# A change to a kernel

A Trainium2 kernel in raw Bass. Each change is traced through the code before it is run; then its result is given, and at the end why.

## The inputs

From the reference program:

~~~python
kernel_name = 'mk_perceiver_d1_seqx_r4_670a15'
~~~

The reference program's inputs, by name, type and shape:

~~~text
x: float32 [4, 256, 256]
ctx_1024: float32 [4, 4096, 256]
L0_xattn_w1_w: float32 [256, 256]
L0_xattn_w1_b: float32 [256]
L0_xattn_w2_w: float32 [256, 512]
L0_xattn_w2_b: float32 [256]
L0_attn_q_w: float32 [256, 256]
L0_attn_q_b: float32 [256]
L0_attn_k_w: float32 [256, 256]
L0_attn_k_b: float32 [256]
L0_attn_v_w: float32 [256, 256]
L0_attn_v_b: float32 [256]
L0_attn_o_w: float32 [256, 256]
L0_attn_o_b: float32 [256]
L0_ffn_gate_w: float32 [8, 256]
L0_ffn_wg: float32 [8, 1024, 256]
L0_ffn_wu: float32 [8, 1024, 256]
L0_ffn_wd: float32 [8, 256, 1024]
~~~

## The kernel

This version passes the check below. Parts that the changes do not touch are left out, as marked.

~~~python
import concourse.bass as bass
from concourse import mybir
from contextlib import ExitStack
F32 = mybir.dt.float32
F32R = mybir.dt.float32r
I32 = mybir.dt.int32
ALU = mybir.AluOpType
ACT = mybir.ActivationFunctionType
X_AXIS = mybir.AxisListType.X
P = 128
BATCH, NTOK, D = 4, 256, 256
KEYS = 4096
TOK = BATCH * NTOK
TILES = TOK // P
TPB = NTOK // P
DUOS = TILES // 2
DC = D // P
KT = KEYS // P
BANK = 512
TPG = BANK // P
CHUNKS = KEYS // BANK
PIECES = KEYS // BANK
PAIR = 2
PAIRS = KT // PAIR
HEADS, DH, WIN = 16, 16, 64
HPC = P // DH
SEEN = [P, P + WIN]
KEY0 = [0, P - WIN]
UNITS = [(t, hc) for t in range(2) for hc in range(DC)]
GROUPS = [HPC * (t + 1) // 4 for t, _ in UNITS]
GROUP0 = [sum(GROUPS[:u]) for u in range(len(UNITS))]
E, INNER, TOPK = 8, 1024, 2
IC = INNER // P
# ... lines 34 to 36 left out
SLOT_TILES = (TOK * TOPK + E * (P - 1)) // P
SLOTS = SLOT_TILES * P
ROW = D + 2
# ... lines 40 to 50 left out
def perceiver(nc, x, ctx, w1_w, w1_b, w2_w, w2_b, q_w, q_b, k_w, k_b, v_w, v_b, o_w, o_b,
              gate_w, wg, wu, wd, out):
    stack = ExitStack()
    with stack:
        def sb(name, cols, dt=F32):
            return stack.enter_context(nc.sbuf_tensor(name, [P, cols], dt))
        def sem(name):
            return stack.enter_context(nc.semaphore(name))
        wt_dram = nc.dram_tensor("turned_weights", [E, P, NMAT * MAT], F32).ap()
        xg_dram = nc.dram_tensor("rows_by_expert", [SLOTS, ROW], F32).ap()
# ... lines 61 to 75 left out
        xn_f, xnT_f, w1T_f, w1_nat, w2_nat, q_nat, k_nat, v_nat, o_nat = cut(
            region_s, [TILES * D, DC * TOK, DC * D, DC * D, DC * 2 * D, DC * D, DC * D, DC * D, DC * D])
        xn = xn_f.rearrange("p (t d) -> p t d", t=TILES)
        xnT = xnT_f.rearrange("p (c n) -> p c n", c=DC)
        w1T = w1T_f.rearrange("p (c n) -> p c n", c=DC)
        qT_f, kT_f, v_f, x2nT_f, sl0, sl1, sl2, sl3 = cut(region_a, [DC * TOK] * 4 + [HPC * P] * 2 + [HPC * NTOK] * 2)
        qT, kT, x2nT = [r.rearrange("p (c n) -> p c n", c=DC) for r in (qT_f, kT_f, x2nT_f)]
# ... lines 83 to 94 left out
        rows = [r.rearrange("p (t d) -> p t d", t=TILES) for r in (rows0, rows1)]
# ... lines 96 to 104 left out
        bfT_t = sb("bfT", DC * TOK)
        bfT = bfT_t[:, :].rearrange("p (c n) -> p c n", c=DC)
# ... lines 107 to 117 left out
        qwT = sb("qwT", DC * D)[:, :].rearrange("p (c n) -> p c n", c=DC)
        kwT = sb("kwT", DC * D)[:, :].rearrange("p (c n) -> p c n", c=DC)
        vwT = sb("vwT", DC * D)[:, :].rearrange("p (c n) -> p c n", c=DC)
        owT = sb("owT", DC * D)[:, :].rearrange("p (c n) -> p c n", c=DC)
        gwT = sb("gwT", DC * E)[:, :].rearrange("p (c e) -> p c e", c=DC)
        ident = sb("ident", P)
        no_row = sb("no_row", ROW)
# ... lines 125 to 130 left out
        qbc = sb("qb_cols", DC)
        kbc = sb("kb_cols", DC)
# ... lines 133 to 150 left out
        above_f, ties_f, cmp23_f = cut(region_w[:, 4 * MAT - 2048:4 * MAT], [TILES * E * E] * 2 + [SLOT_TILES * (E - 1)])
# ... lines 152 to 156 left out
        nth = [sb(f"choice{n}", TILES * E)[:, :].rearrange("p (t e) -> p t e", t=TILES) for n in range(TOPK)]
# ... lines 158 to 161 left out
        picked = [sb(f"picked{n}", TILES * E)[:, :].rearrange("p (t e) -> p t e", t=TILES) for n in range(TOPK)]
        psel = [sb(f"prob{n}", TILES) for n in range(TOPK)]
# ... lines 164 to 166 left out
        slotf = [sb(f"slotf{n}", TILES) for n in range(TOPK)]
        slot = [sb(f"slot{n}", TILES, I32) for n in range(TOPK)]
        before = sb("chosen_before", TILES * E)[:, :].rearrange("p (t e) -> p t e", t=TILES)
# ... lines 170 to 174 left out
        tileno = sb("tile_numbers", SLOT_TILES)
        owner_f = sb("owner_f", SLOT_TILES)
        owner = sb("owner", SLOT_TILES, I32)
        cmp23 = cmp23_f.rearrange("p (j e) -> p j e", j=SLOT_TILES)
        psum = stack.enter_context(nc.psum_tensor("psum", [P, 8 * BANK], F32))
        bank = [psum[:, n * BANK:(n + 1) * BANK] for n in range(8)]
        consts = sem("consts")
        pool_step = sem("pool_step")
        x_loaded = [sem(f"x_loaded{s}") for s in range(DUOS)]
        w1_loaded, w2_loaded, small_loaded, biases_loaded = sem("w1_loaded"), sem("w2_loaded"), sem("small_loaded"), sem("biases_loaded")
        zero_stored = sem("zero_stored")
# ... lines 186 to 190 left out
        setup_done, setup_act, setup_dve = sem("setup_done"), sem("setup_act"), sem("setup_dve")
# ... lines 192 to 196 left out
        max_ready, exp_done = sem("max_ready"), sem("exp_done")
        probs_turned, probsT_high, probsT_ready = sem("probs_turned"), sem("probsT_high"), sem("probsT_ready")
        pv_done = sem("pv_done")
# ... lines 200 to 206 stand in the diff
        inv_ready, normed = sem("inv_ready"), sem("normed")
        local_turned, localT_ready, localpv_done = sem("local_turned"), sem("localT_ready"), sem("localpv_done")
        heads_ready = sem("heads_ready")
        p2c_done = sem("p2c_done")
        p3_done, p3_act, logits_out = sem("p3_done"), sem("p3_act"), sem("logits_out")
        lm_ready, gate_exp = sem("lm_ready"), sem("gate_exp_done")
        chosen_ready, counts_done, ranks_done = sem("chosen_ready"), sem("counts_done"), sem("ranks_done")
# ... lines 214 to 220 stand in the diff
        xg_turned, xgT_high, xgT_ready = sem("xg_turned"), sem("xgT_high"), sem("xgT_ready")
        high_ready, low_ready = sem("high_ready"), sem("low_ready")
# ... lines 223 to 232 left out
        small = [(w1_nat.rearrange("p (c n) -> p c n", c=DC), w1_w.rearrange("(c p) n -> p c n", p=P)),
                 (w2_nat.rearrange("p (c n) -> p c n", c=DC), w2_w.rearrange("(c p) n -> p c n", p=P)),
                 (q_nat.rearrange("p (c n) -> p c n", c=DC), q_w.rearrange("(c p) n -> p c n", p=P)),
                 (k_nat.rearrange("p (c n) -> p c n", c=DC), k_w.rearrange("(c p) n -> p c n", p=P)),
                 (v_nat.rearrange("p (c n) -> p c n", c=DC), v_w.rearrange("(c p) n -> p c n", p=P)),
                 (o_nat.rearrange("p (c n) -> p c n", c=DC), o_w.rearrange("(c p) n -> p c n", p=P))]
        biases = [(b1c[:, :], w1_b.rearrange("(c p) -> p c", p=P)),
                 (b2r[:, :], w2_b.rearrange("(a n) -> a n", a=1).broadcast_to([P, D])),
                 (vbr[:, :], v_b.rearrange("(a n) -> a n", a=1).broadcast_to([P, D])),
                 (obr[:, :], o_b.rearrange("(a n) -> a n", a=1).broadcast_to([P, D])),
# ... lines 243 to 245 left out
        biases += [(cols[:, :], b.rearrange("(c p) -> p c", p=P)) for cols, b in ((qbc, q_b), (kbc, k_b))]
# ... lines 247 to 249 left out
        def _(sp):
            for s in range(DUOS):
                sp.dma_start(xr[:, 2 * s:2 * s + 2, :], x.rearrange("b (t p) d -> p (b t) d", p=P)[:, 2 * s:2 * s + 2, :]).then_inc(x_loaded[s], 16)
            for (dst, src), loaded in zip(small, (w1_loaded, w2_loaded) + (small_loaded,) * (len(small) - 2)):
                sp.dma_start(dst, src).then_inc(loaded, 16)
            def load_ctx(b, n, quarters):
                src = ctx[bass.ds(b, 1)].rearrange("a (p t) d -> p (a t) d", p=P)
                for q in quarters:
                    t = slice(q * KT // 4, (q + 1) * KT // 4)
                    sp.dma_start(ctx_sb[n][:, t, :], src[:, t, :]).then_inc(ctx_loaded[n][q], 16)
            def load_piece(b, k):
                e = b * EPB + k // NMAT
                m = k % NMAT
                if m < 2:
                    src = (wg, wu)[m][bass.ds(e, 1)].rearrange("a (c p) n -> p (a c) n", p=P)
                    dst = w_nat[k % 2].rearrange("p (c n) -> p c n", c=IC)
                else:
                    src = wd[bass.ds(e, 1)].rearrange("a (c p) n -> p (a c) n", p=P)
                    dst = w_nat[k % 2].rearrange("p (c n) -> p c n", c=DC)
                sp.dma_start(dst, src).then_inc(w_loaded[k % 2], 16)
            def store_piece(b, k):
                e = b * EPB + k // NMAT
                m = k % NMAT
                if k == WAITING:
                    sp.wait_ge(waiting_out, b * MATGROUPS + MATGROUPS)
                else:
                    sp.wait_ge(w_out, b * GPB_ACT + (k + 1 - (k > WAITING)) * MATGROUPS + FIRST)
                sp.dma_start(wt_dram[bass.ds(e, 1), :, m * MAT:(m + 1) * MAT].rearrange("a p n -> p (a n)"),
# ... lines 278 to 281 left out
            def two_batches(i, more):
                for n in range(2):
                    b = i * 2 + n
                    for k in range(PPB):
# ... lines 286 to 290 left out
                        if k < 4 and (n == 0 or more):
                            if k == 0:
                                sp.wait_ge(pv_done, b * PAIRS + FIRST)
                            load_ctx(b + 1, 1 - n, [k])
            with sp.Fori(0, BATCH // 2 - 1) as i:
                two_batches(i, True)
            two_batches(BATCH // 2 - 1, False)
            sp.wait_ge(owner_ready, 1)
            for n in range(2):
                sp.wait_ge(w_stored[n], 16 * E * NMAT // 2 + FIRST)
            def expert_rows(j):
                e = sp.value_load(owner[0:1, bass.ds(j, 1)], min_val=0, max_val=E - 1)
                return wt_dram[bass.ds(e, 1), :, :].rearrange("a p n -> p (a n)")
            def load_rows(j, n, waits):
                if waits:
                    sp.wait_ge(xgT_ready, j - 1)
                sp.dma_start(xg[n], xg_dram[bass.ds(j * P, P), :]).then_inc(xg_loaded[n], 16)
            def load_up(j, n, waits):
                rows = expert_rows(j)
                if waits:
                    sp.wait_ge(low_ready, (j - 1) * 4)
                sp.dma_start(w_up[n], rows[:, 0:2 * MAT]).then_inc(up_loaded[n], 16)
            def load_down(j, n, waits):
                rows = expert_rows(j)
                if waits:
                    sp.wait_ge(y_done, j - 1)
# ... lines 317 to 326 stand in the diff
            load_rows(3, 1, True)
            load_up(3, 1, True)
            load_down(2, 0, True)
            with sp.Fori(4, SLOT_TILES - 1, 2) as j2:
                load_rows(j2, 0, True)
                load_up(j2, 0, True)
                load_down(j2 - 1, 1, True)
                load_rows(j2 + 1, 1, True)
                load_up(j2 + 1, 1, True)
                load_down(j2, 0, True)
            load_rows(SLOT_TILES - 1, 0, True)
            load_up(SLOT_TILES - 1, 0, True)
            load_down(SLOT_TILES - 2, 1, True)
            load_down(SLOT_TILES - 1, 0, True)
            for n in range(2):
                sp.wait_ge(y_stored[n], 16 * ((SLOT_TILES + 1 - n) // 2))
            for t in range(TILES):
                sp.dma_start(y_of[:, t].rearrange("p k d -> p (k d)"),
                             y_dram[t * P * TOPK:(t + 1) * P * TOPK, :].rearrange("(p k) d -> p (k d)", k=TOPK)).then_inc(y_loaded[t], 16)
            for t in range(TILES):
                sp.wait_ge(out_ready, t + 1)
                sp.dma_start(out.rearrange("b (t p) d -> p (b t) d", p=P)[:, t, :], x3n[:, t, :]).then_inc(out_stored, 16)
            sp.wait_ge(out_stored, 16 * TILES)
        @block.gpsimd
        def _(pool):
# ... lines 352 to 354 left out
            nc.gpsimd.iota(no_row[:, D + 1:ROW], pattern=[[0, 1]], base=RESULTS, channel_multiplier=1,
# ... lines 356 to 372 left out
            nc.gpsimd.iota(tileno[:, :], pattern=[[1, SLOT_TILES]], base=0, channel_multiplier=0,
# ... lines 374 to 381 left out
                nc.gpsimd.affine_select(out=mask[t][:, :], in_=mask[t][:, :], compare_op=ALU.is_ge, fill=MASKED, base=WIN - t * P + KEY0[t],
                                        pattern=[[1, SEEN[t]]], channel_multiplier=-1).then_inc(consts, 1)
# ... lines 384 to 392 stand in the diff
                    if n == 0:
                        pool.wait_ge(scores_done, i * (2 * TPB * CHUNKS) + FIRST)
                        for m in range(2):
                            nc.gpsimd.tensor_copy(bf_hi[:, m], bfT[:, :, bass.ds(i * (2 * NTOK) + m * NTOK, NTOK)]).then_inc(queries_high, 1)
                    for g in range(0, PAIRS, 2):
# ... lines 398 to 403 left out
                        if g == 0 or g >= 4:
                            nc.gpsimd.tensor_tensor(pool_pause[:, g:g + 1], zeros[:, 0:1], zeros[:, 0:1], ALU.add)
                        nc.gpsimd.tensor_copy(val_hi[:, g % 4], ctx_sb[n][:, g * PAIR:(g + 1) * PAIR, :]).then_inc(val_high[0], 1)
            pool.wait_ge(pv_done, BATCH * PAIRS + FIRST)
# ... lines 408 to 413 stand in the diff
            pool.wait_ge(p2_act, 4 + 2 * DC)
            def local_queries(b, u):
                t, hc = UNITS[u]
                src = qT[:, hc, bass.ds(b * NTOK + t * P, P)].rearrange("p (a n) -> p a n", a=1).broadcast_to([P, HPC, P])
                own = head_rows[:, :].rearrange("p (h a) -> p h a", a=1).broadcast_to([P, HPC, P])
                nc.gpsimd.tensor_tensor(q_own[u % 2], src, own, ALU.mult).then_inc(q_ready, 1)
            def local_norm(b, u):
                t = UNITS[u][0]
                pool.wait_ge(inv_ready, b * len(UNITS) + u + 1)
                part = local[u][:, :, KEY0[t]:KEY0[t] + SEEN[t]]
                nc.gpsimd.tensor_tensor(part, part, hinv[:, u, :].rearrange("p (h a) -> p h a", a=1).broadcast_to([P, HPC, SEEN[t]]),
# ... lines 425 to 441 left out
            for n in range(TOPK):
                nc.gpsimd.iota(rows[n][:, :, D + 1], pattern=[[P * TOPK, TILES]], base=n, channel_multiplier=TOPK,
                               allow_small_or_imprecise_dtypes=True).then_inc(rows_ready, 1)
            pool.wait_ge(rows_ready, TOPK + 2)
            pool.wait_ge(probs_written, TOPK)
            pool.wait_ge(zero_stored, 16)
            for n in range(TOPK):
                pool.wait_ge(slots_ready, n + 1)
# ... lines 450 to 456 stand in the diff
                    pool.wait_ge(y_stored[1 - n], before)
                if j is not 0:
                    pool.wait_ge(paused, j)
                nc.gpsimd.tensor_tensor(pool_pause[:, 0:1], zeros[:, 0:1], zeros[:, 0:1], ALU.add).then_inc(paused, 1)
                pool.indirect_dma_start(
                    out=y_dram, out_offset=bass.IndirectOffsetOnAxis(ap=target[n][:, :], axis=0),
                    in_=yt[n], in_offset=None).then_inc(y_stored[n], 16)
            store_results(0, 0, None)
            store_results(1, 1, 16)
            with pool.Fori(2, SLOT_TILES - 1, 2) as j2:
                for n in range(2):
                    store_results(j2 + n, n, j2 * 8 + n * 16)
            store_results(SLOT_TILES - 1, 0, SLOT_TILES // 2 * 16)
        @block.scalar
        def _(act):
            def deviation(k, s):
                two = slice(2 * s, 2 * s + 2)
                act.wait_ge(var_ready, k * DUOS + s + 1)
                nc.scalar.activation(sd[:, two], mv[:, two, 1], ACT.Sqrt, bias=eps_c[:, :]).then_inc(sd_ready, 1)
            def turned_norm(k, dst, banks, done, at, out):
                deviation(k, 0)
                for s in range(DUOS):
                    if s + 1 < DUOS:
                        deviation(k, s + 1)
                    act.wait_ge(done, at + s)
                    copy(dst[:, :, 2 * s * P:(2 * s + 2) * P], bank[banks[s]].rearrange("p (c n) -> p c n", c=DC)).then_inc(out, 1)
            def copy(dst, src):
                return nc.scalar.activation(dst, src, ACT.Copy)
            with nc.allow_non_contiguous_dma(reason="a few small columns, once"):
                for dst, src in biases:
                    act.dma_start(dst, src).then_inc(biases_loaded, 16)
            act.wait_ge(consts, N_CONST)
            nc.scalar.activation(act_pause[:, :], zeros[:, 0:1], ACT.Sqrt)
            for s, dst in enumerate((w1T, w2T[:, 0:DC, :], w2T[:, DC:2 * DC, :])):
# ... lines 491 to 507 stand in the diff
                    b = i * 2 + n
                    def expert_out(g):
# ... lines 510 to 513 left out
                        copy(w_turn[k % 2][:, (g % MATGROUPS) * BANK:(g % MATGROUPS + 1) * BANK], bank[4 + g % 2]).then_inc(w_out, 1)
                    def ctx_out(ch):
                        for c in range(DC):
# ... lines 517 to 521 left out
                            copy(ctxT_hi[:, ch % 2, c, :], bank[c]).then_inc(ctxT_high, 1)
                    def probs(k):
                        for t in range(TPB):
                            part = scores[t][:, k * (KEYS // PIECES):(k + 1) * (KEYS // PIECES)]
                            nc.scalar.activation(part, part, ACT.Exp, bias=nmax[:, t:t + 1],
                                                 accum_out=lpart[:, t, k:k + 1]).then_inc(exp_done, 1)
                    def values_high(g):
                        if g >= 4:
                            act.wait_ge(pv_done, b * PAIRS + g - 3 + FIRST)
                        copy(val_hi[:, g % 4], ctx_sb[n][:, g * PAIR:(g + 1) * PAIR, :]).then_inc(val_high[1], 1)
# ... lines 532 to 542 left out
                    for g in range(PAIRS):
                        act.wait_ge(probs_turned, b * PAIRS + g + 1 + FIRST)
                        act.wait_ge(pv_done, b * PAIRS + max(g - 1, 0) + FIRST)
                        copy(pT_hi[:, g % 2], bank[g % 2].rearrange("p (k n) -> p k n", k=PAIR)).then_inc(probsT_high, 1)
                        if g % 2 == 0 and g // 2 + 2 < PIECES:
                            probs(g // 2 + 2)
                        elif g % 2 == 1 and g + 2 < PAIRS:
                            values_high(g + 2)
# ... lines 551 to 561 stand in the diff
                act.wait_ge(bias_ready, b * len(UNITS) + u + 1)
                for h in range(HPC):
                    part = local[u][:, h, KEY0[t]:KEY0[t] + SEEN[t]]
                    last = nc.scalar.activation(part, part, ACT.Exp, bias=hbias[:, u, h:h + 1], scale=float(DH) ** -0.5,
# ... lines 566 to 576 left out
            turned_norm(2, x3nT, range(DUOS), p3_done, 1, p3_act)
            for half in range(2):
                t = slice(half * TPG, (half + 1) * TPG)
                copy(rows[1][:, t, 0:D], x3n[:, t, :]).then_inc(rows_ready, 1)
# ... lines 581 to 583 left out
            def group_of(j, n, g):
                return w_up[n].rearrange("p (m c n) -> p m c n", m=2, c=DC)[:, g // 2, :, g % 2 * BANK:(g % 2 + 1) * BANK]
            def high(j, n, g):
                copy(w_hi[:, g % 3], group_of(j, n, g)).then_inc(high_ready, 1)
            def tile_step(j, n, first=False, last=False):
# ... lines 589 to 592 left out
                nc.scalar.activation(silu[n][:, 0:BANK], bank[0], ACT.Silu).then_inc(silu_ready, 1)
                act.wait_ge(g_done, j * 2 + 2)
                nc.scalar.activation(silu[n][:, BANK:INNER], bank[1], ACT.Silu).then_inc(silu_ready, 1)
# ... lines 596 to 602 left out
            def tile_hidT(j, n):
                for half in range(2):
                    act.wait_ge(hid_turned, j * 2 + half + 1)
                    copy(hidT[n][:, half * BANK:(half + 1) * BANK], bank[4 + half]).then_inc(hidT_ready, 1)
# ... lines 607 to 610 left out
            with act.Fori(1, SLOT_TILES - 2, 2) as j2:
                tile_step(j2, 1)
                tile_step(j2 + 1, 0)
            tile_step(SLOT_TILES - 2, 1)
            tile_step(SLOT_TILES - 1, 0, last=True)
            tile_hidT(SLOT_TILES - 1, 0)
        @block.vector
        def _(dve):
            step = [0]
            def then(ins):
                step[0] += 1
                ins.then_inc(dve_step, 1)
                dve.wait_ge(dve_step, step[0])
            def statistics(k, s):
# ... lines 625 to 627 left out
                then(last)
# ... lines 629 to 631 left out
            def normalise(k, s, dst):
                two = slice(2 * s, 2 * s + 2)
                dve.wait_ge(sd_ready, k * DUOS + s + 1)
                then(nc.vector.reciprocal(rstd[:, two], sd[:, two]))
                for t in range(2 * s, 2 * s + 2):
                    nc.vector.tensor_scalar(dst[:, t, :], xr[:, t, :], mv[:, t, 0:1], rstd[:, t:t + 1],
                                            ALU.subtract, ALU.mult).then_inc(xn_ready, 1)
            def layer_norm(k, dst, before):
                for s in range(DUOS):
                    before(s)
                    statistics(k, s)
                    if s > 0:
                        normalise(k, s - 1, dst)
# ... lines 645 to 653 stand in the diff
                                        ALU.add).then_inc(setup_dve, 1)
            step_at = step[0]
            PER = 2
            with dve.Fori(0, BATCH // 2) as i:
                for n in range(2):
# ... lines 659 to 669 left out
                    if n == 0:
                        for m in range(2):
                            dve.wait_ge(queries_high, i * 2 + m + 1)
                            nc.vector.tensor_tensor(bf_lo[:, m], bfT[:, :, bass.ds(i * (2 * NTOK) + m * NTOK, NTOK)],
                                                    bf_hi[:, m].bitcast(F32), ALU.subtract).then_inc(queries_ready, 1)
                    for ch in range(CHUNKS):
                        if ch + 1 < CHUNKS:
                            ctx_low(ch + 1)
                        for t in range(TPB):
                            dve.wait_ge(scores_done, b * (CHUNKS * TPB) + (ch * TPB + t + 1) + FIRST)
                            nc.vector.tensor_scalar(scores[t][:, ch * BANK:(ch + 1) * BANK], bank[2 + t], 1.0, LOWEST, ALU.mult, ALU.max,
# ... lines 681 to 684 left out
                    def waiting_piece(g):
# ... lines 686 to 689 left out
                        nc.vector.tensor_copy(w_turn[WAITING % 2][:, g * BANK:(g + 1) * BANK], bank[4 + at % 2]).then_inc(waiting_out, 1)
# ... lines 691 to 709 left out
                    then_b(nc.vector.tensor_reduce(lsum[:, :], lpart, axis=X_AXIS, op=ALU.add), 1)
# ... lines 711 to 716 left out
                    for t in range(TPB):
                        part = xr[:, bass.ds(b * TPB + t, 1), :].rearrange("p a d -> p (a d)")
                        last = nc.vector.scalar_tensor_tensor(out=part, in0=bank[6][:, t * D:(t + 1) * D], scalar=linv[:, t:t + 1], in1=part,
                                                              op0=ALU.mult, op1=ALU.add)
                    last.then_inc(x1_ready, 1)
            step[0] += BATCH * PER
            dve.wait_ge(x1_ready, BATCH + FIRST)
            dve.wait_ge(probs_turned, BATCH * PAIRS + FIRST)
            layer_norm(1, x2n, lambda s: None)
# ... lines 726 to 732 stand in the diff
            dve.wait_ge(p2_dve, 4)
            dve.wait_ge(zeroed, 1 + DC)
            def local_values(b):
                dve.wait_ge(localpv_done, b * len(UNITS) + FIRST)
                for t in range(TPB):
                    dst = v_own[:, t].rearrange("p c (h n) -> p (c h) n", h=HPC)[:, :, 0:DH]
                    last = nc.vector.tensor_copy(dst, v_tok[:, bass.ds(b * TPB + t, 1), :].rearrange("p a (h n) -> p (a h) n", n=DH))
                last.then_inc(v_ready, 1)
            def local_max(b, u):
# ... lines 742 to 745 left out
                for h in range(HPC):
                    at = (u * HPC * P if t == 0 else 0) + h * wide
                    last = nc.vector.tensor_tensor_reduce(
                        out=local[u][:, h, KEY0[t]:KEY0[t] + SEEN[t]], in0=psum[:, at:at + SEEN[t]], in1=mask[t][:, :],
                        scale=1.0, scalar=LOWEST, op0=ALU.add, op1=ALU.max, accum_out=hmax[:, u, h:h + 1])
# ... lines 751 to 761 left out
            def local_out(b, u):
                t, hc = UNITS[u]
                dve.wait_ge(localpv_done, b * len(UNITS) + u + 1 + FIRST)
                nc.vector.tensor_copy(headsT[:, hc, bass.ds(b * NTOK + t * P, P)], bank[6 + u % 2][:, 0:P]).then_inc(heads_ready, 1)
# ... lines 766 to 783 left out
            def output(s):
                dve.wait_ge(p2c_done, s + 1)
                part = xr[:, 2 * s:2 * s + 2, :]
                then(nc.vector.tensor_tensor(part, part, bank[s].rearrange("p (t d) -> p t d", t=2), ALU.add))
            layer_norm(2, x3n, output)
            dve.wait_ge(p3_done, 5)
            then(nc.vector.tensor_copy(lo, bank[4][:, 0:TILES * E].rearrange("p (t e) -> p t e", t=TILES)))
            def over_e(col):
                return col.rearrange("p (t a) -> p t a", a=1).broadcast_to([P, TILES, E])
            then(nc.vector.tensor_reduce(lmax[:, :], lo, axis=X_AXIS, op=ALU.max))
            nc.vector.tensor_tensor(ex, lo, over_e(lmax[:, :]), ALU.subtract).then_inc(lm_ready, 1)
            other = lo.rearrange("p t (a f) -> p t a f", a=1).broadcast_to([P, TILES, E, E])
            own = lo.rearrange("p t (e a) -> p t e a", a=1).broadcast_to([P, TILES, E, E])
            nc.vector.tensor_tensor(above, other, own, ALU.is_gt)
            then(nc.vector.tensor_tensor(ties, other, own, ALU.is_equal))
# ... lines 799 to 803 left out
            nc.vector.tensor_scalar(chosen, place, float(TOPK) - 0.5, None, ALU.is_lt).then_inc(chosen_ready, 1)
# ... lines 805 to 809 left out
            nc.vector.tensor_reduce(csum[:, :], chosen.rearrange("p t e -> p e t"), axis=X_AXIS, op=ALU.add).then_inc(sums_ready, 1)
# ... lines 811 to 820 left out
            for n in range(TOPK):
                nc.vector.tensor_tensor(rows[n][:, :, D], psel[n][:, :], ginv[:, :], ALU.mult).then_inc(probs_written, 1)
# ... lines 823 to 837 left out
            then(nc.vector.tensor_tensor(cmp23, tileno[:, :].rearrange("p (j a) -> p j a", a=1).broadcast_to([P, SLOT_TILES, E - 1]),
                                         first[:, 1:E].rearrange("p (a e) -> p a e", a=1).broadcast_to([P, SLOT_TILES, E - 1]), ALU.is_ge))
            then(nc.vector.tensor_reduce(owner_f[:, :], cmp23, axis=X_AXIS, op=ALU.add))
            nc.vector.tensor_copy(owner[:, :], owner_f[:, :]).then_inc(owner_ready, 1)
            def tile_xgT(j, n):
                dve.wait_ge(xg_turned, j + 1)
                nc.vector.tensor_copy(way[n][:, :], xg[n][:, D:ROW])
# ... lines 845 to 847 left out
            def low(n, g, count):
                dve.wait_ge(high_ready, count)
                whole = w_up[n].rearrange("p (m c n) -> p m c n", m=2, c=DC)[:, g // 2, :, g % 2 * BANK:(g % 2 + 1) * BANK]
                nc.vector.tensor_tensor(w_lo[:, g % 3], whole, w_hi[:, g % 3].bitcast(F32), ALU.subtract).then_inc(low_ready, 1)
            def tile_hid(j, n):
                for half in range(2):
                    dve.wait_ge(silu_ready, j * 2 + half + 1)
                    dve.wait_ge(u_done, j * 2 + half + 1)
                    cols = slice(half * BANK, (half + 1) * BANK)
                    last = nc.vector.tensor_tensor(hid[n][:, cols], silu[n][:, cols], bank[2 + half], ALU.mult)
# ... lines 858 to 882 left out
            with dve.Fori(3, SLOT_TILES - 2, 2) as j2:
                tile_step(j2, 1)
                tile_step(j2 + 1, 0)
            tile_step(SLOT_TILES - 2, 1)
            tile_step(SLOT_TILES - 1, 0, last=True)
            then(tile_way(SLOT_TILES - 1, 0, 16 * (SLOT_TILES // 2)))
            tile_y(SLOT_TILES - 1, 0)
            for t in range(TILES):
                dve.wait_ge(y_loaded[t], 16)
                then(nc.vector.tensor_tensor(x3n[:, t, :], y_of[:, t, 0, :], y_of[:, t, 1, :], ALU.add))
                nc.vector.tensor_tensor(x3n[:, t, :], x3n[:, t, :], xr[:, t, :], ALU.add).then_inc(out_ready, 1)
        @block.tensor
        def _(pe):
            def turn(dst, src):
                return nc.tensor.transpose(dst, src, ident[0:src.shape[0], 0:src.shape[0]])
            def turn_two(k, s, src, dst):
                pe.wait_ge(xn_ready, k * TILES + 2 * s + 2)
                for c in range(DC):
                    for t in range(2):
                        last = turn(dst[:, (c * 2 + t) * P:(c * 2 + t + 1) * P], src[:, 2 * s + t, c * P:(c + 1) * P])
                return last
            pe.wait_ge(consts, N_CONST)
            def turn_weight(nat, width, f0, s):
# ... lines 906 to 937 stand in the diff
                    def turn_ctx(ch):
                        if ch % 2 == 0:
                            pe.wait_ge(ctx_loaded[n][ch // 2], i * 16 + 16)
                        for c in range(DC):
# ... lines 942 to 945 left out
                            for k in range(TPG):
                                last = turn(bank[c][:, k * P:(k + 1) * P], ctx_sb[n][:, ch * TPG + k, c * P:(c + 1) * P])
                            last.then_inc(ctx_turned, 1)
                    def score(ch):
# ... lines 950 to 952 left out
                        for t in range(TPB):
                            pe.wait_ge(scores_out, b * (TPB * CHUNKS) + max(ch - 1, 0) * TPB + (t + 1 if ch else 0) + FIRST)
                            for c in range(DC):
                                for m, (q, k) in enumerate(((bf_lo, ctxT_hi), (bf_hi, ctxT_lo), (bf_hi, ctxT_hi))):
# ... lines 957 to 959 left out
                    def turn_expert(g):
# ... lines 961 to 967 left out
                        for q in range(TPG):
# ... lines 969 to 973 left out
                            last = turn(bank[4 + g % 2][:, q * P:(q + 1) * P], src)
# ... lines 975 to 984 left out
                    def turn_probs(g):
# ... lines 986 to 991 left out
                        for k in range(PAIR):
                            for t in range(TPB):
                                at = k * NTOK + t * P
                                last = turn(bank[g % 2][:, at:at + P], scores[t][:, (g * PAIR + k) * P:(g * PAIR + k + 1) * P])
                        last.then_inc(probs_turned, 1)
                    def weigh(g):
# ... lines 998 to 1001 left out
                        for k in range(PAIR):
                            for c in range(DC):
                                for m, (v, p) in enumerate(((val_lo, pT_hi), (val_hi, pT_lo), (val_hi, pT_hi))):
# ... lines 1005 to 1018 left out
                            last = nc.tensor.matmul(bank[6][:, t * D:(t + 1) * D], oT[:, c, t * P:(t + 1) * P], w2T[:, DC + c, :],
                                                    start=c == 0, stop=c == DC - 1)
# ... lines 1021 to 1038 stand in the diff
                for t in range(2):
# ... lines 1040 to 1046 stand in the diff
            def local_score(b, u):
                t, hc = UNITS[u]
                pe.wait_ge(q_ready, b * len(UNITS) + u + 1)
                pe.wait_ge(row_max, b * len(UNITS) + u + FIRST)
                for h in range(HPC):
                    at = u * HPC * P + h * P if t == 0 else h * NTOK
                    last = nc.tensor.matmul(psum[:, at:at + SEEN[t]], q_own[u % 2][:, h, :],
                                            kT[:, hc, bass.ds(b * NTOK + KEY0[t], SEEN[t])], start=True, stop=True)
                last.then_inc(local_done, 1)
            def local_turn(b, u, g):
# ... lines 1057 to 1059 left out
                for k in range(TPG):
                    h, kt = (g * TPG + k) // tiles, k % tiles
                    last = turn(bank[4 + at % 2][:, k * P:(k + 1) * P], local[u][:, h, kt * P:(kt + 1) * P])
                last.then_inc(local_turned, 1)
            def local_weigh(b, u):
                t, hc = UNITS[u]
# ... lines 1066 to 1069 left out
                for g in range(GROUPS[u]):
                    pe.wait_ge(localT_ready, b * sum(GROUPS) + GROUP0[u] + g + 1 + FIRST)
                    for k in range(TPG):
                        h, kt = (g * TPG + k) // tiles, k % tiles
                        last = nc.tensor.matmul(bank[6 + u % 2][:, 0:P], v_own[:, kt, hc, h * P:(h + 1) * P], pT[:, (GROUP0[u] + g) % 4, k, :],
# ... lines 1075 to 1092 left out
            for s in range(4):
                for t in range(2):
                    for c in range(DC):
                        last = nc.tensor.matmul(bank[s][:, t * D:(t + 1) * D], headsT[:, c, (2 * s + t) * P:(2 * s + t + 1) * P],
                                                owT[:, c, :], start=c == 0, stop=c == DC - 1)
# ... lines 1098 to 1105 left out
            for s in range(DUOS):
# ... lines 1107 to 1109 left out
            last = logits(DUOS - 1)
# ... lines 1111 to 1191 left out
~~~

## The check

Each version is built for the chip and then run in the instruction-level simulator with its race detector on. The run must end, and the outputs must be finite and agree with the reference within bounds. A version can fail by a data race, a semaphore race, a deadlock, NaN or inf, wrong values, a read of memory that it has not written, or a refusal by the build. The simulator fills memory that was never written with NaN and refuses most reads of bytes that still belong to an earlier tile.

## Change 1, to the kernel above

~~~diff
--- before.py
+++ after.py
@@ -200,7 +200,7 @@
         w_turned, w_out, waiting_out = sem("w_turned"), sem("w_out"), sem("waiting_out")
         oT_ready = sem("oT_ready")
         fused_done, x1_ready = sem("fused_done"), sem("x1_ready")
-        p2_done, p2_act, p2_dve = sem("p2_done"), sem("p2_act"), sem("p2_dve")
+        p2_done, proj_done, p2_act, p2_dve = sem("p2_done"), sem("proj_done"), sem("p2_act"), sem("p2_dve")
         zeroed = sem("zeroed")
         q_ready, v_ready = sem("q_ready"), sem("v_ready")
         local_done, row_max, bias_ready, local_exp = sem("local_done"), sem("row_max"), sem("bias_ready"), sem("local_exp")
@@ -214,7 +214,7 @@
         sums_ready = sem("sums_ready")
         rows_ready, probs_written = sem("rows_ready"), sem("probs_written")
         slots_ready, owner_ready = sem("slots_ready"), sem("owner_ready")
-        scattered = sem("scattered")
+        scattered = [sem(f"scattered{n}") for n in range(TOPK)]
         up_loaded = [sem(f"up_loaded{n}") for n in range(2)]
         down_loaded = [sem(f"down_loaded{n}") for n in range(2)]
         xg_loaded = [sem(f"xg_loaded{n}") for n in range(2)]
@@ -317,10 +317,11 @@
                 sp.dma_start(w_down[n], rows[:, 2 * MAT:3 * MAT]).then_inc(down_loaded[n], 16)
             load_up(0, 0, False)
             load_down(0, 0, False)
-            sp.wait_ge(scattered, 16 * TOPK * TILES)
+            sp.wait_ge(scattered[0], 16 * TILES)
+            load_up(1, 1, False)
+            sp.wait_ge(scattered[1], 16 * TILES)
             for n in range(2):
                 load_rows(n, n, False)
-            load_up(1, 1, False)
             load_down(1, 1, False)
             load_rows(2, 0, True)
             load_up(2, 0, True)
@@ -384,9 +385,7 @@
             nc.gpsimd.affine_select(out=head_rows[:, :], in_=head_rows[:, :], compare_op=ALU.is_ge, fill=0.0, base=DH - 1,
                                     pattern=[[DH, HPC]], channel_multiplier=-1).then_inc(consts, 1)
             pool.wait_ge(consts, N_CONST)
-            pool.dma_start(xg_dram.rearrange("(t p) d -> p t d", p=P),
-                           no_row[:, :].rearrange("p (a d) -> p a d", a=1).broadcast_to([P, SLOT_TILES, ROW])).then_inc(zero_stored, 16)
-            pool.wait_ge(setup_act, 15)
+            pool.wait_ge(setup_act, 11)
             with pool.Fori(0, BATCH // 2) as i:
                 for n in range(2):
                     b = i * 2 + n
@@ -408,6 +407,8 @@
             pool.wait_ge(w_turned, BATCH * GPB + FIRST)
             for n in range(2):
                 pool.wait_ge(w_stored[n], 16 * E * NMAT // 2 + FIRST)
+            pool.dma_start(xg_dram.rearrange("(t p) d -> p t d", p=P),
+                           no_row[:, :].rearrange("p (a d) -> p a d", a=1).broadcast_to([P, SLOT_TILES, ROW])).then_inc(zero_stored, 16)
             nc.gpsimd.memset(v_own_f, 0.0).then_inc(zeroed, 1)
             for hc in range(DC):
                 nc.gpsimd.memset(local[DC + hc][:, :, 0:KEY0[1]], 0.0).then_inc(zeroed, 1)
@@ -450,7 +451,7 @@
                 for t in range(TILES):
                     pool.indirect_dma_start(
                         out=xg_dram, out_offset=bass.IndirectOffsetOnAxis(ap=slot[n][:, t:t + 1], axis=0),
-                        in_=rows[n][:, t, :], in_offset=None).then_inc(scattered, 16)
+                        in_=rows[n][:, t, :], in_offset=None).then_inc(scattered[n], 16)
             def store_results(j, n, before):
                 pool.wait_ge(y_ready, j + 1)
                 if before is not None:
@@ -491,17 +492,17 @@
                 act.wait_ge(setup_done, s + 1)
                 copy(dst, bank[s].rearrange("p (c n) -> p c n", c=DC)).then_inc(setup_act, 1)
             turned_norm(0, xnT, range(3, 7), setup_done, 4, setup_act)
-            for s, dst in enumerate((qwT, kwT, vwT, owT)):
-                act.wait_ge(setup_done, 8 + s)
-                copy(dst, bank[(7 + s) % 8].rearrange("p (c n) -> p c n", c=DC)).then_inc(setup_act, 1)
             act.wait_ge(biases_loaded, 16 * len(biases))
             nc.scalar.activation(b1c[:, :], b1c[:, :], ACT.Copy, scale=float(D) ** -0.5).then_inc(b1_scaled, 1)
             act.wait_ge(b1_scaled, 1)
             for s in range(4):
-                act.wait_ge(setup_done, 12 + s)
+                act.wait_ge(setup_done, 8 + s)
                 kc, half = s // 2, s % 2
-                nc.scalar.activation(bfT[:, kc, half * BANK:(half + 1) * BANK], bank[3 + s], ACT.Identity,
+                nc.scalar.activation(bfT[:, kc, half * BANK:(half + 1) * BANK], bank[(2, 7, 0, 1)[s]], ACT.Identity,
                                      bias=b1c[:, kc:kc + 1], scale=float(D) ** -0.5).then_inc(setup_act, 1)
+            for s, dst in enumerate((qwT, kwT, vwT, owT)):
+                act.wait_ge(setup_done, 16 + s)
+                copy(dst, bank[(2, 7, 3, 4)[s]].rearrange("p (c n) -> p c n", c=DC)).then_inc(setup_act, 1)
             nc.scalar.activation(act_pause[:, :], zeros[:, 0:1], ACT.Exp)
             with act.Fori(0, BATCH // 2) as i:
                 for n in range(2):
@@ -551,11 +552,10 @@
                     for g in range(BESIDE * CHUNKS + MATGROUPS, GPB):
                         expert_out(g)
             turned_norm(1, x2nT, range(DUOS), p2_done, 1, p2_act)
-            for s in range(4, 4 + 4 * DC):
-                act.wait_ge(p2_done, s + 1)
-                dst, bias = ((qT, qbc), (kT, kbc))[(s - 4) // (2 * DC)]
-                c, half = (s - 4) // 2 % DC, s % 2
-                nc.scalar.activation(dst[:, c, half * BANK:(half + 1) * BANK], bank[s % 8], ACT.Identity,
+            for s in range(4 * DC):
+                act.wait_ge(proj_done, s + 1)
+                half, (dst, bias), c = s // (2 * DC), ((qT, qbc), (kT, kbc))[s // DC % 2], s % DC
+                nc.scalar.activation(dst[:, c, half * BANK:(half + 1) * BANK], bank[(4 + s) % 8], ACT.Identity,
                                      bias=bias[:, c:c + 1]).then_inc(p2_act, 1)
             def local_softmax(b, u):
                 t = UNITS[u][0]
@@ -645,9 +645,9 @@
                 normalise(k, DUOS - 1, dst)
             layer_norm(0, xn, lambda s: dve.wait_ge(x_loaded[s], 16))
             for s in range(4):
-                dve.wait_ge(setup_done, 16 + s)
+                dve.wait_ge(setup_done, 12 + s)
                 part = xr[:, 2 * s:2 * s + 2, :]
-                then(nc.vector.tensor_tensor(part, part, bank[(7, 2, 3, 4)[s]].rearrange("p (t d) -> p t d", t=2), ALU.add))
+                then(nc.vector.tensor_tensor(part, part, bank[3 + s].rearrange("p (t d) -> p t d", t=2), ALU.add))
                 if s == 0:
                     dve.wait_ge(biases_loaded, 16 * len(biases))
                 nc.vector.tensor_tensor(part, part, b2r[:, :].rearrange("p (a d) -> p a d", a=1).broadcast_to([P, 2, D]),
@@ -726,7 +726,7 @@
             dve.wait_ge(xn_ready, 2 * TILES)
             then(nc.vector.tensor_tensor(xr, xr, obr[:, :].rearrange("p (a d) -> p a d", a=1).broadcast_to([P, TILES, D]), ALU.add))
             for s in range(4):
-                dve.wait_ge(p2_done, 4 + 4 * DC + s + 1)
+                dve.wait_ge(proj_done, 4 * DC + s + 1)
                 nc.vector.tensor_tensor(v_tok[:, 2 * s:2 * s + 2, :], bank[(4 + 4 * DC + s) % 8].rearrange("p (t d) -> p t d", t=2),
                                         vbr[:, :].rearrange("p (a d) -> p a d", a=1).broadcast_to([P, 2, D]),
                                         ALU.add).then_inc(p2_dve, 1)
@@ -906,32 +906,33 @@
                 w = nat.rearrange("p (c n) -> p c n", c=DC)
                 for f in range(2):
                     for o in range(DC):
-                        last = turn(bank[s % 8][:, (f * DC + o) * P:(f * DC + o + 1) * P], w[:, o, (f0 + f) * P:(f0 + f + 1) * P])
+                        last = turn(bank[s][:, (f * DC + o) * P:(f * DC + o + 1) * P], w[:, o, (f0 + f) * P:(f0 + f + 1) * P])
                 return last
             for s, (nat, width, f0, loaded) in enumerate(((w1_nat, D, 0, w1_loaded), (w2_nat, 2 * D, 0, w2_loaded), (w2_nat, 2 * D, DC, w2_loaded))):
                 pe.wait_ge(loaded, 16)
                 turn_weight(nat, width, f0, s).then_inc(setup_done, 1)
             for s in range(DUOS):
                 turn_two(0, s, xn, bank[3 + s]).then_inc(setup_done, 1)
-            pe.wait_ge(small_loaded, 16 * (len(small) - 2))
-            for s, nat in enumerate((q_nat, k_nat, v_nat, o_nat)):
-                if s > 0:
-                    pe.wait_ge(setup_act, s)
-                turn_weight(nat, D, 0, 7 + s).then_inc(setup_done, 1)
             pe.wait_ge(setup_act, 7)
             for s in range(4):
                 kc, half = s // 2, s % 2
                 for c in range(DC):
-                    last = nc.tensor.matmul(bank[3 + s], w1T[:, c, kc * P:(kc + 1) * P], xnT[:, c, half * BANK:(half + 1) * BANK],
+                    last = nc.tensor.matmul(bank[(2, 7, 0, 1)[s]], w1T[:, c, kc * P:(kc + 1) * P], xnT[:, c, half * BANK:(half + 1) * BANK],
                                             start=c == 0, stop=c == DC - 1)
                 last.then_inc(setup_done, 1)
-            for s, (to, free) in enumerate(((7, 8), (2, 11), (3, 12), (4, 13))):
-                pe.wait_ge(setup_act, free)
+            for s in range(4):
                 for t in range(2):
                     for c in range(DC):
-                        last = nc.tensor.matmul(bank[to][:, t * D:(t + 1) * D], xnT[:, c, (2 * s + t) * P:(2 * s + t + 1) * P],
+                        last = nc.tensor.matmul(bank[3 + s][:, t * D:(t + 1) * D], xnT[:, c, (2 * s + t) * P:(2 * s + t + 1) * P],
                                                 w2T[:, c, :], start=c == 0, stop=c == DC - 1)
                 last.then_inc(setup_done, 1)
+            pe.wait_ge(small_loaded, 16 * (len(small) - 2))
+            pe.wait_ge(setup_act, 9)
+            for s, nat in enumerate((q_nat, k_nat, v_nat, o_nat)):
+                if s >= 2:
+                    pe.wait_ge(setup_dve, s - 1)
+                turn_weight(nat, D, 0, (2, 7, 3, 4)[s]).then_inc(setup_done, 1)
+            pe.wait_ge(setup_act, 15)
             with pe.Fori(0, BATCH // 2) as i:
                 for n in range(2):
                     b = i * 2 + n
@@ -1021,18 +1022,22 @@
                     last.then_inc(fused_done, 1)
             pe.wait_ge(x1_ready, BATCH + FIRST)
             pe.wait_ge(w_out, BATCH * GPB_ACT + FIRST)
+            def project(s):
+                half, w, hc = s // (2 * DC), (qwT, kwT)[s // DC % 2], s % DC
+                if s >= 4:
+                    pe.wait_ge(p2_act, s - 3)
+                for c in range(DC):
+                    last = nc.tensor.matmul(bank[(4 + s) % 8], w[:, c, hc * P:(hc + 1) * P], x2nT[:, c, half * BANK:(half + 1) * BANK],
+                                            start=c == 0, stop=c == DC - 1)
+                last.then_inc(proj_done, 1)
             for s in range(DUOS):
                 turn_two(1, s, x2n, bank[s]).then_inc(p2_done, 1)
+                if s >= 1:
+                    pe.wait_ge(p2_act, 2)
+                    project(s - 1)
             pe.wait_ge(p2_act, 4)
-            for s in range(4, 4 + 4 * DC):
-                w = (qwT, kwT)[(s - 4) // (2 * DC)]
-                hc, half = (s - 4) // 2 % DC, s % 2
-                if s >= 8:
-                    pe.wait_ge(p2_act, s - 7)
-                for c in range(DC):
-                    last = nc.tensor.matmul(bank[s % 8], w[:, c, hc * P:(hc + 1) * P], x2nT[:, c, half * BANK:(half + 1) * BANK],
-                                            start=c == 0, stop=c == DC - 1)
-                last.then_inc(p2_done, 1)
+            for s in range(DUOS - 1, 4 * DC):
+                project(s)
             for s in range(4):
                 at = 4 + 4 * DC + s
                 pe.wait_ge(p2_act, at - 7)
@@ -1040,7 +1045,7 @@
                     for c in range(DC):
                         last = nc.tensor.matmul(bank[at % 8][:, t * D:(t + 1) * D], x2nT[:, c, (2 * s + t) * P:(2 * s + t + 1) * P],
                                                 vwT[:, c, :], start=c == 0, stop=c == DC - 1)
-                last.then_inc(p2_done, 1)
+                last.then_inc(proj_done, 1)
             pe.wait_ge(p2_act, 4 + 4 * DC)
             pe.wait_ge(p2_dve, 4)
             pe.wait_ge(zeroed, 1 + DC)
~~~

### Trace

1. Hunks in order.
   - Semaphores: `proj_done` is added, and `scattered` becomes two.
   - SP: `load_up(1, 1, False)` moves between the waits on `scattered[0]` and `scattered[1]`.
   - Pool: the `no_row` store to `xg_dram` moves behind the batch loop, and its `setup_act` wait drops from 15 to 11. The scatters increment `scattered[n]`.
   - ACT setup: `bfT` comes first, from banks 2, 7, 0, 1. The four weights follow, from banks 2, 7, 3, 4.
   - ACT phase 2: waits go to `proj_done`, with order half, matrix, c.
   - DVE: setup reads banks 3..6 at `setup_done` 12+s, and values wait on `proj_done`.
   - PE: setup is reordered, and `project` is interleaved with the phase 2 turns.

2. Setup counts.
   - PE increments `setup_done` for 3 weights (1..3), 4 norm turns (4..7), 4 `bfT` matmuls (8..11), 4 `w2T` products (12..15) and 4 weight turns (16..19).
   - ACT waits 1..3, 4..7, `8 + s`, then `16 + s`. DVE waits `12 + s`. Each wait names its own producer.
   - ACT's `setup_act` runs 3, 7, 11, 15. All counters have one incrementing engine.

3. Are the banks free for `bfT`? `pe.wait_ge(setup_act, 7)` covers ACT's reads of banks 0..2 and 3..6, and it also makes `w1T`, `w2T` and `xnT` complete. Bank 7 has had no earlier setup user in the printed lines. The `w2T` products into banks 3..6 rest on the same 7. Both places are clean.

4. Weight turns.
   - s=0 goes to bank 2 and s=1 to bank 7. ACT's reads of those are `setup_act` 8 and 9, and `pe.wait_ge(setup_act, 9)` closes them.
   - s=2 goes to bank 3 with `setup_dve` ≥ 1. s=3 goes to bank 4 with `setup_dve` ≥ 2.
   - DVE's step s reads bank 3+s in the first add, `then` waits for it, and the second add increments. The count therefore covers the read.
   - ACT reads (2, 7, 3, 4), the same list that PE writes.

5. Can setup lock up? PE at `setup_dve` 1 needs DVE s=0, which needs `setup_done` 12 and the biases. Both are earlier on PE or from a DMA. ACT's `bfT` needs only `setup_done` 8..11, `b1_scaled` and the biases. PE at `setup_act` 15 needs turns it has already issued. There is no cycle.

6. Entry to the batch loop: `setup_act` 15 frees banks 0, 1, 2, 3, 4 and 7 of ACT's reads. What of DVE's reads of banks 5 (s=2) and 6 (s=3), for which PE has no printed `setup_dve` wait?
   - Scores need `bf_lo` and `ctxT_lo`, which DVE makes after setup in its own strict FIFO, so anything behind the first score is ordered.
   - `turn_expert(1)` writes bank 5, and the lines placing it are left out.
   - The kernel before the change had DVE's last setup read (s=3) on bank 4, and `turn_expert(0)` writes bank 4. That version ran clean under the detector, so whatever orders `turn_expert(0)` stands behind all four DVE steps. Bank 5 comes later on PE. Those unseen lines are unchanged, so the same edge covers bank 5.
   - Bank 6 is first used by the attention sums, well behind the scores.

7. Overlays in `region_s`: its cut adds up to 2048+2048+512+512+1024+4·512 = 8192 columns, and two score rows of 4096 would fill the same 8192. Could scores overwrite `q_nat` while it is being turned later than before? DVE writes scores only after `scores_done` from PE matmuls behind the turns, and the Trainium skill's TensorE page says matmuls complete in program order. This is closed.

8. Pool at `setup_act` 11: the loop reads `bfT`. Its four activations are now increments 8..11, so 11 is exactly their completion, as 15 was. The first writes are to `val_hi` and `bf_hi`, whose placement is left out. An overlap with `owT` and its sisters is excluded, since those have their own `sb` tensors.

9. The `no_row` store: `no_row` is its own tensor, complete at `pool.wait_ge(consts, N_CONST)`. The store now precedes the memsets and still precedes `pool.wait_ge(zero_stored, 16)` before any scatter. SP reads `xg_dram` only after both scatter counts. The order zero, scatter, load is kept by semaphores.

10. Phase 2 on PE.
    - s=0 turns to bank 0. s=1 turns to bank 1, then waits `p2_act` 2, then `project(0)` goes to bank 4 with half 0, `qwT`, hc 0.
    - Half 0 is columns 0..511 of `x2nT`, tiles 0..3, which are the copies for s=0 and s=1. The count 2 is right.
    - s=2 gives `project(1)`: bank 5, `qwT`, hc 1. s=3 gives `project(2)`: bank 6, `kwT`, hc 0.
    - After `p2_act` 4 come `project(3)` in bank 7 and `project(4)` in bank 0, half 1, with all of `x2nT` present. `project(7)` goes to bank 3 and needs `p2_act` 4.

11. Can PE hang at `p2_act` 2? ACT's copy for s=1 first runs `deviation(1, 2)`, which needs DVE `statistics(1, 2)`. That follows `normalise(1, 0)`, fed by `sd_ready` from ACT's earlier deviation. Turn s=1 needs `normalise(1, 1)`, which needs deviation 1, issued at s=0. DVE never waits on PE here, so this moves.

12. Are banks 4, 5, 6 free this early? `pe.wait_ge(w_out, ...)` covers ACT's expert reads, and `pe.wait_ge(x1_ready, ...)` covers DVE's earlier reads of banks 4, 5 and 6. ACT meanwhile reads banks 0..3 only, so no bank is shared.

13. ACT decode: s=0,1 give qT c 0,1 half 0. s=2,3 give kT half 0. s=4..7 give the same with half 1. The bank `(4 + s) % 8` matches. Its increments are 5..12. Values: at=12 waits `p2_act` 5, which frees bank 4. at=15 waits 8, which frees bank 7. DVE waits `proj_done` 9..12. Final waits of 12 match, Pool's included. ACT writes `qT` only after its own four `x2nT` copies, each behind its turn, so any overlay with `x2n` is no looser than before.

14. Scatter split: each semaphore gets 8 DMAs of 16, and `16 * TILES` = 128 is the full total, so no partial count can satisfy it. `load_up(1, 1)` now overlaps the second scatter, which reads `rows[1]` and `slot[1]`. Does `w_up[1]` share bytes with `rows1`? The cuts are in left-out lines. `owner` is ready by `owner_ready`, and `wt_dram` is complete by both `w_stored` waits. Printed lines show no overlap, while `load_down(1, 1)` stays behind the second wait. This stays the one open place.

15. Weighing: every count, bank and order printed agrees. The riskiest access is the load into `w_up[1]` beside the second scatter, where only `sp.wait_ge(scattered[0], 16 * TILES)` stands. It closes if the overlay is with `rows0` alone. Next is the early `project(0)`, closed by `pe.wait_ge(p2_act, 2)`. The forecast is a pass, with a data race as the residual risk.

Verdict before the run: it passes the check (chance of passing: 80 in 100).

### Result

The version passed the check.

## Why change 1 passed

A near version failed with a semaphore race:

~~~text
SemaphoreRace: SP (I-195) waits for semaphore $184 scattered >= 128, which can be met by Pool (I-730) (incremented it to 16), Pool (I-733) (incremented it to 32), Pool (I-736) (incremented it to 48), Pool (I-739) (incremented it to 64), Pool (I-742) (incremented it to 80), Pool (I-745) (incremented it to 96), Pool (I-748) (incremented it to 112), Pool (I-751) (incremented it to 128) and also by Pool (I-755) (incremented it to 144), Pool (I-758) (incremented it to 160), Pool (I-761) (incremented it to 176), Pool (I-764) (incremented it to 192), Pool (I-767) (incremented it to 208), Pool (I-770) (incremented it to 224), Pool (I-773) (incremented it to 240), Pool (I-776) (incremented it to 256) [cut]
~~~

From that version to this one:

~~~diff
--- before.py
+++ after.py
@@ -215,5 +215,5 @@
         rows_ready, probs_written = sem("rows_ready"), sem("probs_written")
         slots_ready, owner_ready = sem("slots_ready"), sem("owner_ready")
-        scattered = sem("scattered")
+        scattered = [sem(f"scattered{n}") for n in range(TOPK)]
         up_loaded = [sem(f"up_loaded{n}") for n in range(2)]
         down_loaded = [sem(f"down_loaded{n}") for n in range(2)]
@@ -318,7 +318,7 @@
             load_up(0, 0, False)
             load_down(0, 0, False)
-            sp.wait_ge(scattered, 16 * TOPK * TILES // 2)
+            sp.wait_ge(scattered[0], 16 * TILES)
             load_up(1, 1, False)
-            sp.wait_ge(scattered, 16 * TOPK * TILES)
+            sp.wait_ge(scattered[1], 16 * TILES)
             for n in range(2):
                 load_rows(n, n, False)
@@ -452,5 +452,5 @@
                     pool.indirect_dma_start(
                         out=xg_dram, out_offset=bass.IndirectOffsetOnAxis(ap=slot[n][:, t:t + 1], axis=0),
-                        in_=rows[n][:, t, :], in_offset=None).then_inc(scattered, 16)
+                        in_=rows[n][:, t, :], in_offset=None).then_inc(scattered[n], 16)
             def store_results(j, n, before):
                 pool.wait_ge(y_ready, j + 1)
~~~

The easiest place to break is the split wait on the scatters. Pool issues eight indirect DMAs for n=0 and eight for n=1, each adding 16. SP wants to start `load_up(1, 1, False)` after the first eight.

The near version kept one semaphore and waited for 128 of its 256. Its message lists the first eight increments (16 to 128) and also later ones (144 to 256) as able to meet that wait. Such a wait is a semaphore race when the increments it did not count are ordered neither after the wait nor after the increments it counted. The DMA page gives the physical reason: a DMA's 16 engines finish independently, so with a shared semaphore a later DMA's early engine completions can fill the count before an earlier one has landed.

Here `.then_inc(scattered[n], 16)` gives each group its own semaphore. `sp.wait_ge(scattered[0], 16 * TILES)` asks for 8 × 16 = 128, the whole total of `scattered[0]`, and `scattered[1]` likewise. Only all eight DMAs of the group can meet either wait. `load_rows` still stands behind both waits, so no row is read before all 16 scatters have landed.

On a chip. No chip run of this version is shown, and a pass in the simulator leaves that open.

The trace in hindsight. The forecast was right. Step 14 decided it: each semaphore gets 8 DMAs of 16 and the wait is for the full 128.

Step 13 is false in "Final waits of 12 match, Pool's included": Pool has `pool.wait_ge(p2_act, 4 + 2 * DC)`, which is 8. In the new ACT order, 8 covers only half 0 of `qT` and `kT`; half 1 of `qT` comes at 9 and 10. Pool's first queries, of batch 0, lie in half 0. Later batches are likely held by PE, which waits `pe.wait_ge(p2_act, 4 + 4 * DC)` before local scores, but Pool's loop is left out.

Steps 6, 8 and 14 leaned on left-out lines. The pass settles, for the simulator, banks 5 and 6, Pool's wait of 8, and the `w_up[1]` load beside the second scatter.

To carry over. When one wait on a DMA semaphore is split to release work after the first group, check that each wait equals the full total of its own semaphore, or that every increment it does not count is ordered after the wait or after the increments it counts. When an engine's output order changes, recount what each unchanged partial wait on its counter now covers.
